# A change to a kernel

A Trainium2 kernel in Tile for eight cores. Each change is traced through the code before it is run; then its result is given, and at the end why.

## The inputs

From the reference program:

~~~python
kernel_name = 'mk_adj_preln_d2_adj_r2_700eb2'
~~~

The reference program's inputs, by name, type and shape, before any split over the cores:

~~~text
x: bfloat16 [6144, 128]
adj: bfloat16 [6144, 6144]
L0_gnn_u: bfloat16 [6144, 2]
L0_gnn_W1: bfloat16 [128, 128]
L0_gnn_b1: bfloat16 [128]
L0_gnn_W2: bfloat16 [128, 128]
L0_gnn_b2: bfloat16 [128]
L0_gnn_Wg: bfloat16 [256, 128]
L0_gnn_bg: bfloat16 [128]
L0_gnn_Wn: bfloat16 [128, 2]
L0_gnn_bn: bfloat16 [2]
L0_gnn_g_in: bfloat16 [128]
L0_gnn_b_in: bfloat16 [128]
L0_gnn_g_out: bfloat16 [128]
L0_gnn_b_out: bfloat16 [128]
L1_gnn_W: bfloat16 [128, 128]
L1_gnn_b: bfloat16 [128]
L1_gnn_a_s: bfloat16 [128, 1]
L1_gnn_a_r: bfloat16 [128, 1]
~~~

## The kernel

This version passes the check below. Lines that stand in the diff are not repeated here, as marked.

~~~python
from concourse import mybir
import concourse.bass as bass
A = mybir.AluOpType
F = mybir.ActivationFunctionType
BF = mybir.dt.bfloat16
F32 = mybir.dt.float32
R8 = ("core_a", "core_b", "hbm")
# ... lines 8 to 13 stand in the diff
    return ap.rearrange("(o d) -> o d", o=1)
def col(ap):
    return ap.rearrange("(d o) -> d o", o=1)
def kernel(tc, ins, outs):
    nc = tc.nc
# ... lines 19 to 313 stand in the diff
~~~

## The check

Each version is built for the chip and then run in the instruction-level simulator with its race detector on. The run must end, and the outputs must be finite and agree with the reference within bounds. A version can fail by a data race, a semaphore race, a deadlock, NaN or inf, wrong values, a read of memory that it has not written, or a refusal by the build. The simulator fills memory that was never written with NaN and refuses most reads of bytes that still belong to an earlier tile. Tile gives a tile its slot at its first write; tiles of one tag take their slots in the order in which the code first writes them, while other ready work may be reordered; a deadlock over slots is found when the kernel is built. The race detector takes semaphore waits and drains, with what follows from them, as order. Queue order serves between TensorE's matmuls and transposes, except in the row-tile case below; on another engine it does not order a compute instruction's write after an earlier compute instruction's read, whatever the distance. It also counts as data races, when nothing orders them, two engines on one PSUM bank and 32-partition quadrant, reads included; two matmuls from different row tiles of one tiling mode into one bank and quadrant; and two Pool instructions in which different Q7 cores both read or both write the same 16 partitions, the cores being counted from each operand's start partition. A wait on an engine's compute instruction covers its earlier compute instructions. Most reads of SBUF or PSUM bytes last written under another tensor's name are refused, padding included.

## Change 1, to the kernel above

~~~diff
--- before.py
+++ after.py
@@ -8,6 +8,7 @@
 NT = 6
 NJ = 48
 HW = 132
+NA = 4
 def input_shard_spec():
     return {"adj": (R8, None), "x": (R8, None), "L0_gnn_u": (R8, None)}
 def row(ap):
@@ -19,295 +20,364 @@
     V, S, T, G, SP = nc.vector, nc.scalar, nc.tensor, nc.gpsimd, nc.sync
     adj, out = ins["adj"], outs[0]
     groups = [list(range(8))]
-    natural = (0, 1)
-    with tc.sbuf_pool(name="const", bufs=1) as cp, tc.sbuf_pool(name="big", bufs=1) as big:
-        early = tc.sbuf_pool(name="early", bufs=1)
-        ea = early.__enter__()
-        def ct(shape, dt, name):
-            return ea.tile(shape, dt, name=name)
+    with tc.sbuf_pool(name="const", bufs=1) as cp, tc.sbuf_pool(name="big", bufs=1) as big, \
+            tc.sbuf_pool(name="ep", bufs=1) as ep, tc.sbuf_pool(name="l1", bufs=3) as l1:
         def kt(shape, dt, name):
             return cp.tile(shape, dt, name=name)
         AT = big.tile([128, NT, NJ, 128], BF, name="AT")
         NM = big.tile([128, NT, NJ, 128], BF, name="NM")
-        zall = big.tile([128, 8, NT, 128], BF, name="zall")
-        hall = big.tile([128, 8, NT, HW], BF, name="hall")
-        hmine = ct([128, NT, HW], BF, "hmine")
-        zmine = ct([128, NT, 128], BF, "zmine")
-        xb = ct([128, NT, 128], BF, "xb")
-        ub = ct([128, NT, 2], BF, "ub")
-        SP.dma_start(out=xb[:], in_=ins["x"][:, :].rearrange("(t p) d -> p t d", p=128))
-        S.dma_start(out=ub[:], in_=ins["L0_gnn_u"][:, :].rearrange("(t p) d -> p t d", p=128))
-        gin = ct([128, 128], BF, "gin")
-        bin_ = ct([128, 128], BF, "bin_")
-        gout = ct([128, 128], BF, "gout")
-        bout = ct([128, 128], BF, "bout")
-        S.dma_start(out=gin[:], in_=ins["L0_gnn_g_in"][:].partition_broadcast(128))
-        S.dma_start(out=bin_[:], in_=ins["L0_gnn_b_in"][:].partition_broadcast(128))
-        wn = ct([128, 2], BF, "wn")
-        S.dma_start(out=wn[:], in_=ins["L0_gnn_Wn"][:, :])
-        bnr = ct([128, 2], BF, "bnr")
-        S.dma_start(out=bnr[:], in_=ins["L0_gnn_bn"][:].partition_broadcast(128))
-        if True:
-            nats = []
-            for it in natural:
-                an = NM[:, 4 + it, :, :]
-                SP.dma_start(out=an, in_=adj[it * 128:(it + 1) * 128, :].rearrange("p (j q) -> p j q", q=128))
-                nats.append(an)
-            w1 = ct([128, 128], BF, "w1")
-            w2 = ct([128, 128], BF, "w2")
-            wg1 = ct([128, 128], BF, "wg1")
-            wg2 = ct([128, 128], BF, "wg2")
-            wl = ct([128, 128], BF, "wl")
-            asr = ct([128, 2], BF, "asr")
-            bl1 = ct([128, 1], BF, "bl1")
-            brow = ct([1, 4, 128], BF, "brow")
-            S.dma_start(out=w1[:], in_=ins["L0_gnn_W1"][:, :])
-            S.dma_start(out=w2[:], in_=ins["L0_gnn_W2"][:, :])
-            S.dma_start(out=wg1[:], in_=ins["L0_gnn_Wg"][0:128, :])
-            S.dma_start(out=wg2[:], in_=ins["L0_gnn_Wg"][128:256, :])
-            S.dma_start(out=wl[:], in_=ins["L1_gnn_W"][:, :])
-            S.dma_start(out=asr[:, 0:1], in_=ins["L1_gnn_a_r"][:, :])
-            S.dma_start(out=asr[:, 1:2], in_=ins["L1_gnn_a_s"][:, :])
-            S.dma_start(out=bl1[:], in_=col(ins["L1_gnn_b"][:]))
-            for k, nm in enumerate(("L0_gnn_b1", "L0_gnn_bg", "L0_gnn_b2", "L1_gnn_b")):
-                S.dma_start(out=brow[:, k, :], in_=row(ins[nm][:]))
-            S.dma_start(out=gout[:], in_=ins["L0_gnn_g_out"][:].partition_broadcast(128))
-            S.dma_start(out=bout[:], in_=ins["L0_gnn_b_out"][:].partition_broadcast(128))
-            ident = kt([128, 128], BF, "ident")
-            ones = kt([128, 128], BF, "ones")
-            mhalf = kt([128, NT], F32, "mhalf")
-            G.memset(ident[:], 0.0)
-            G.affine_select(out=ident[:], in_=ident[:], compare_op=A.not_equal, fill=1.0, base=0,
-                            pattern=[[-1, 128]], channel_multiplier=1)
-            G.memset(ones[:], 1.0)
-            G.memset(mhalf[:], -0.5)
-            zrow = kt([1, 512], BF, "zrow")
-            G.memset(zrow[:], 0.0)
-            with tc.psum_pool(name="pro", bufs=1) as pro, tc.psum_pool(name="ptr", bufs=2) as ptr, \
-                    tc.sbuf_pool(name="wk", bufs=1) as wk:
-                def rstd(dst, var_ap, n):
-                    V.tensor_scalar(out=dst, in0=var_ap, scalar1=1e-5, scalar2=None, op0=A.add)
-                    G.tensor_tensor(out=dst, in0=dst, in1=mhalf[:, 0:n], op=A.pow)
-                def stats(src, n, tag, pool):
-                    st = pool.tile([128, NT, 6], F32, name="st" + tag)
-                    mv = pool.tile([128, NT, 2], F32, name="mv" + tag)
-                    rs = pool.tile([128, NT], F32, name="rs" + tag)
-                    for t in range(n):
-                        V.bn_stats(out=st[:, t, :], in_=src[:, t, :])
-                    for t in range(n):
-                        V.bn_aggr(out=mv[:, t, :], in_=st[:, t, :])
-                    rstd(rs[:, 0:n], mv[:, 0:n, 1], n)
-                    return mv, rs
-                dwn = ct([128, 2, 128], BF, "dwn")
-                V.tensor_scalar(out=dwn[:, 0, :], in0=ident[:], scalar1=wn[:, 1:2], scalar2=None, op0=A.mult)
-                V.tensor_scalar(out=dwn[:, 1, :], in0=ident[:], scalar1=wn[:, 0:1], scalar2=-1.0, op0=A.mult, op1=A.mult)
-                pwd = pro.tile([128, 512], F32, name="pm")
-                T.matmul(pwd[:, 0:128], lhsT=ones[:], rhs=dwn[:, 0, :], start=True, stop=False)
-                T.matmul(pwd[:, 0:128], lhsT=ones[:], rhs=dwn[:, 1, :], start=False, stop=True)
-                wd = ct([128, 128], F32, "wd")
-                V.tensor_copy(out=wd[:], in_=pwd[:, 0:128])
-                uc = wk.tile([128, NT, 2], F32, name="uc")
-                V.tensor_scalar(out=uc[:], in0=ub[:], scalar1=1e-10, scalar2=1.0, op0=A.max, op1=A.min)
-                S.activation(out=uc[:], in_=uc[:], func=F.Ln)
-                V.tensor_scalar(out=uc[:], in0=uc[:], scalar1=-1.0, scalar2=1e-10, op0=A.mult, op1=A.add)
-                S.activation(out=uc[:], in_=uc[:], func=F.Ln)
-                gd = wk.tile([128, NT], F32, name="gd")
-                V.tensor_tensor(out=gd[:], in0=uc[:, :, 0], in1=uc[:, :, 1], op=A.subtract)
-                bnd = wk.tile([128, 1], F32, name="bnd")
-                V.tensor_tensor(out=bnd[:], in0=bnr[:, 1:2], in1=bnr[:, 0:1], op=A.subtract)
-                V.tensor_scalar(out=gd[:], in0=gd[:], scalar1=bnd[:], scalar2=None, op0=A.add)
-                mv1, rs1 = stats(xb, NT, "1", wk)
-                nm1 = wk.tile([128, NT], F32, name="nm1")
-                V.scalar_tensor_tensor(out=nm1[:], in0=mv1[:, :, 0], scalar=-1.0, in1=rs1[:], op0=A.mult, op1=A.mult)
-                h = ct([128, NT, 128], F32, "h")
-                for t in range(NT):
-                    S.activation(out=h[:, t, :], in_=xb[:, t, :], func=F.Relu, scale=rs1[:, t:t + 1], bias=nm1[:, t:t + 1])
-                mv2, rs2 = stats(h, NT, "2", wk)
-                xn = NM[:, 3, 0:12, :].bitcast(F32).rearrange("p (t a) b -> p t (a b)", a=2)
-                for t in range(NT):
-                    V.tensor_scalar(out=xn[:, t, :], in0=h[:, t, :], scalar1=mv2[:, t, 0:1], scalar2=rs2[:, t:t + 1],
-                                    op0=A.subtract, op1=A.mult)
-                V.tensor_tensor(out=xn, in0=xn, in1=gin[:, None, :].to_broadcast([128, NT, 128]), op=A.mult)
-                V.tensor_tensor(out=xn, in0=xn, in1=bin_[:, None, :].to_broadcast([128, NT, 128]), op=A.add)
-                lg = NM[:, 3, 12:24, :].bitcast(F32).rearrange("p (t a) b -> p t (a b)", a=2)
-                dl = wk.tile([128, NT], F32, name="dl")
-                V.tensor_tensor(out=lg, in0=xn, in1=wd[:, None, :].to_broadcast([128, NT, 128]), op=A.mult)
-                V.reduce_sum(out=dl[:], in_=lg, axis=mybir.AxisListType.X)
-                gate = ct([128, NT], F32, "gate")
-                V.tensor_tensor(out=dl[:], in0=dl[:], in1=gd[:], op=A.add)
-                V.tensor_scalar(out=gate[:], in0=dl[:], scalar1=0.0, scalar2=None, op0=A.is_gt)
-                for t in range(NT):
-                    V.tensor_scalar(out=zmine[:, t, :], in0=xn[:, t, :], scalar1=gate[:, t:t + 1], scalar2=None, op0=A.mult)
-                with tc.collective(replica_groups=groups, shared_outs=[zall[:]], sems=1) as cc:
-                    inc = cc.remote_dma_broadcast_einops(zall[:], zmine[:], remote_sem=cc.sems[0],
-                                                         repeat="R p t d -> S p R t d")
-                    cc.wait_inc(cc.sems[0], inc, acquire=[zall[:]])
-                xnb = NM[:, 3, 24:30, :]
-                S.copy(out=xnb, in_=xn)
-                xnT = ct([128, NT, 128], BF, "xnT")
-                pt = ptr.tile([128, 8, 128], BF, name="ptr")
-                for t in range(NT):
-                    T.transpose(pt[:, t, :], xnb[:, t, :], ident[:])
-                S.copy(out=xnT[:], in_=pt[:, 0:NT, :])
-                gdg = NM[:, 3, 30:36, :]
-                for t in range(NT):
-                    G.tensor_scalar(out=gdg[:, t, :], in0=ident[:], scalar1=gate[:, t:t + 1], scalar2=None, op0=A.mult)
-                gbc = ct([128, NT, 128], BF, "gbc")
-                for half in range(2):
-                    pg = pro.tile([128, 512], F32, name="pm")
-                    T.matmul(pg[:, 0:384], lhsT=ones[:], rhs=gdg[:, 3 * half:3 * half + 3, :], start=True, stop=True)
-                    S.copy(out=gbc[:, 3 * half:3 * half + 3, :], in_=pg[:, 0:384])
-                xres = ct([128, NT, 128], F32, "xres")
-                G.tensor_tensor(out=xres[:], in0=xb[:], in1=bout[:, None, :].to_broadcast([128, NT, 128]), op=A.add)
-                rhs1 = ct([128, 3, 128], BF, "rhs1")
-                rhs2 = ct([128, 3, 128], BF, "rhs2")
-                G.tensor_scalar(out=rhs1[:, 0, :], in0=w1[:], scalar1=0.5, scalar2=None, op0=A.mult)
-                G.tensor_copy(out=rhs1[:, 1, :], in_=wg1[:])
-                G.tensor_scalar(out=rhs1[:, 2, :], in0=w1[:], scalar1=0.5, scalar2=None, op0=A.mult)
-                G.tensor_scalar(out=rhs2[:, 0, :], in0=w2[:], scalar1=-0.5, scalar2=None, op0=A.mult)
-                G.tensor_copy(out=rhs2[:, 1, :], in_=wg2[:])
-                G.tensor_scalar(out=rhs2[:, 2, :], in0=w2[:], scalar1=0.5, scalar2=None, op0=A.mult)
-                rb1 = ct([1, 3, 128], BF, "rb1")
-                rb2 = ct([1, 3, 128], BF, "rb2")
-                G.tensor_scalar(out=rb1[:, 0, :], in0=brow[:, 0, :], scalar1=0.5, scalar2=None, op0=A.mult)
-                G.tensor_copy(out=rb1[:, 1, :], in_=brow[:, 1, :])
-                G.tensor_scalar(out=rb1[:, 2, :], in0=brow[:, 0, :], scalar1=0.5, scalar2=None, op0=A.mult)
-                G.tensor_scalar(out=rb2[:, 0, :], in0=brow[:, 2, :], scalar1=-0.5, scalar2=None, op0=A.mult)
-                G.memset(rb2[:, 1, :], 0.0)
-                G.tensor_scalar(out=rb2[:, 2, :], in0=brow[:, 2, :], scalar1=0.5, scalar2=None, op0=A.mult)
-                wcat = ct([128, HW], BF, "wcat")
-                wsb = ct([128, 128], BF, "wsb")
-                bcat = ct([1, HW], BF, "bcat")
-                bsb = ct([1, 128], BF, "bsb")
-                G.memset(wcat[:, 128:130], 0.0)
-                G.memset(bcat[:, 128:130], 1.0)
-                ptw = ptr.tile([128, 8, 128], BF, name="ptr")
-                T.transpose(ptw[:, 0, :], wl[:], ident[:])
-                V.tensor_copy(out=wcat[:, 0:128], in_=ptw[:, 0, :])
-                pa = pro.tile([128, 512], F32, name="pm")
-                T.matmul(pa[:, 0:2], lhsT=wl[:], rhs=asr[:], start=True, stop=True)
-                V.tensor_copy(out=wcat[:, 130:132], in_=pa[:, 0:2])
-                V.tensor_copy(out=wsb[:], in_=pa[:, 1:2].to_broadcast([128, 128]))
-                pb = pro.tile([128, 512], F32, name="pm")
-                T.matmul(pb[0:1, 0:2], lhsT=bl1[:], rhs=asr[:], start=True, stop=True)
-                G.tensor_copy(out=bcat[:, 0:128], in_=brow[:, 3, :])
-                V.tensor_copy(out=bcat[:, 130:132], in_=pb[0:1, 0:2])
-                V.tensor_copy(out=bsb[:], in_=pb[0:1, 1:2].to_broadcast([1, 128]))
-                for it, an in zip(natural, nats):
-                    for b in range(6):
-                        pt = ptr.tile([128, 8, 128], BF, name="ptr")
-                        for k in range(8):
-                            T.transpose(pt[:, k, :], an[:, b * 8 + k, :], ident[:])
-                        if b % 2:
-                            S.copy(out=AT[:, it, b * 8:b * 8 + 8, :], in_=pt[:])
-                        else:
-                            V.tensor_copy(out=AT[:, it, b * 8:b * 8 + 8, :], in_=pt[:])
-        for it in range(NT):
-            if it not in natural:
-                SP.dma_start_transpose(out=AT[:, it, :, :], in_=adj[it * 128:(it + 1) * 128, :])
-        for it in range(NT):
-            V.tensor_scalar(out=NM[:, it, :, :], in0=AT[:, it, :, :], scalar1=0.0, scalar2=-1.0, op0=A.is_gt, op1=A.add)
+        zall = big.tile([128, 8 * NT * 128], BF, name="zall")
+        zv = zall[:].rearrange("p (r t d) -> p r t d", r=8, t=NT)
+        hall = [big.tile([128, 8, NA, HW], BF, name="hallA"), big.tile([128, 8, NT - NA, HW], BF, name="hallB")]
+        hmine = kt([128, NT, HW], BF, "hmine")
+        zmine = kt([128, NT, 128], BF, "zmine")
+        scr = NM[:, 2:4, :, :].rearrange("p a j q -> p (a j q)")
+        pos = [0]
+        def sc(dims, dt):
+            n = 1
+            for d in dims:
+                n *= d
+            w = n * (2 if dt == F32 else 1)
+            ap = scr[:, pos[0]:pos[0] + w]
+            pos[0] += w
+            assert pos[0] <= 2 * NJ * 128
+            if dt == F32:
+                ap = ap.bitcast(F32)
+            if len(dims) == 2:
+                ap = ap.rearrange("p (a b) -> p a b", a=dims[0])
+            return ap
+        xb = sc([NT, 128], BF)
+        ub = kt([128, NT, 2], BF, "ub")
+        gin = sc([128], BF)
+        bin_ = sc([128], BF)
+        wnb = sc([128, 2], BF)
+        bnr = kt([128, 2], BF, "bnr")
+        SP.dma_start(out=xb, in_=ins["x"][:, :].rearrange("(t p) d -> p t d", p=128))
+        SP.dma_start(out=ub[:], in_=ins["L0_gnn_u"][:, :].rearrange("(t p) d -> p t d", p=128))
+        SP.dma_start(out=wnb, in_=ins["L0_gnn_Wn"][:, :].partition_broadcast(128))
+        SP.dma_start(out=gin, in_=ins["L0_gnn_g_in"][:].partition_broadcast(128))
+        SP.dma_start(out=bin_, in_=ins["L0_gnn_b_in"][:].partition_broadcast(128))
+        SP.dma_start(out=bnr[:], in_=ins["L0_gnn_bn"][:].partition_broadcast(128))
+        w1 = sc([128], BF)
+        SP.dma_start(out=w1, in_=ins["L0_gnn_W1"][:, :])
+        an = [NM[:, 4, :, :], NM[:, 5, :, :]]
+        SP.dma_start(out=an[0], in_=adj[0:128, :].rearrange("p (j q) -> p j q", q=128))
+        w2 = sc([128], BF)
+        wg = sc([2, 128], BF)
+        wl = sc([128], BF)
+        asr = kt([128, 2], BF, "asr")
+        bl1 = kt([128, 1], BF, "bl1")
+        brow = kt([1, 4, 128], BF, "brow")
+        gout = kt([128, 128], BF, "gout")
+        bout = sc([128], BF)
+        SP.dma_start(out=w2, in_=ins["L0_gnn_W2"][:, :])
+        SP.dma_start(out=wg, in_=ins["L0_gnn_Wg"][:, :].rearrange("(k p) d -> p k d", p=128))
+        SP.dma_start(out=wl, in_=ins["L1_gnn_W"][:, :])
+        SP.dma_start(out=asr[:, 0:1], in_=ins["L1_gnn_a_r"][:, :])
+        SP.dma_start(out=asr[:, 1:2], in_=ins["L1_gnn_a_s"][:, :])
+        SP.dma_start(out=bl1[:], in_=col(ins["L1_gnn_b"][:]))
+        SP.dma_start(out=gout[:], in_=ins["L0_gnn_g_out"][:].partition_broadcast(128))
+        SP.dma_start(out=an[1], in_=adj[128:256, :].rearrange("p (j q) -> p j q", q=128))
+        SP.dma_start(out=bout, in_=ins["L0_gnn_b_out"][:].partition_broadcast(128))
+        for k, nm in enumerate(("L0_gnn_b1", "L0_gnn_bg", "L0_gnn_b2", "L1_gnn_b")):
+            SP.dma_start(out=brow[:, k, :], in_=row(ins[nm][:]))
+        ident = kt([128, 128], BF, "ident")
+        ones = kt([128, 128], BF, "ones")
+        mhalf = kt([128, NT], F32, "mhalf")
+        zrow = kt([1, 400], BF, "zrow")
+        G.memset(mhalf[:], -0.5)
+        G.memset(ident[:], 0.0)
+        G.affine_select(out=ident[:], in_=ident[:], compare_op=A.not_equal, fill=1.0, base=0,
+                        pattern=[[-1, 128]], channel_multiplier=1)
+        G.memset(ones[:], 1.0)
+        G.memset(zrow[:], 0.0)
+        pv_ = tc.psum_pool(name="pv", bufs=2)
+        pv = pv_.__enter__()
+        pe_ = tc.psum_pool(name="pe", bufs=2)
+        pe = pe_.__enter__()
+        ph_ = tc.psum_pool(name="ph", bufs=1)
+        ph = ph_.__enter__()
+        def rstd(dst, var_ap, n):
+            V.tensor_scalar(out=dst, in0=var_ap, scalar1=1e-5, scalar2=None, op0=A.add)
+            G.tensor_tensor(out=dst, in0=dst, in1=mhalf[:, 0:n], op=A.pow)
+        def stats(src, n, st, mv, rs):
+            for t in range(n):
+                V.bn_stats(out=st[:, t, :], in_=src[:, t, :])
+            for t in range(n):
+                V.bn_aggr(out=mv[:, t, :], in_=st[:, t, :])
+            rstd(rs, mv[:, 0:n, 1], n)
+        wk = lambda n, shape: kt([128] + shape, F32, n)
+        uc = wk("uc", [NT, 2])
+        gd = wk("gd", [NT])
+        cb = wk("cb", [4])
+        st1, mv1, rs1, nm1 = wk("st1", [NT, 6]), wk("mv1", [NT, 2]), wk("rs1", [NT]), wk("nm1", [NT])
+        st2, mv2, rs2 = wk("st2", [NT, 6]), wk("mv2", [NT, 2]), wk("rs2", [NT])
+        dot, gate = wk("dot", [NT]), wk("gate", [NT])
+        gateb = kt([128, NT], BF, "gateb")
+        h = sc([NT, 128], F32)
+        hb = kt([128, NT, 128], BF, "hb")
+        xn = sc([NT, 128], BF)
+        wd = sc([128], F32)
+        wdg = sc([128], F32)
+        junk = sc([128], F32)
+        V.tensor_scalar(out=uc[:], in0=ub[:], scalar1=1e-10, scalar2=1.0, op0=A.max, op1=A.min)
+        S.activation(out=uc[:], in_=uc[:], func=F.Ln)
+        V.tensor_scalar(out=uc[:], in0=uc[:], scalar1=-1.0, scalar2=1e-10, op0=A.mult, op1=A.add)
+        S.activation(out=uc[:], in_=uc[:], func=F.Ln)
+        hv = [slice(0, 3), slice(3, 6)]
+        for s_ in hv:
+            stats(xb[:, s_, :], 3, st1[:, s_, :], mv1[:, s_, :], rs1[:, s_])
+        V.tensor_tensor(out=wd, in0=wnb[:, :, 1], in1=wnb[:, :, 0], op=A.subtract)
+        V.scalar_tensor_tensor(out=wdg, in0=wd, scalar=1.0, in1=gin, op0=A.mult, op1=A.mult, accum_out=cb[:, 0:1])
+        V.scalar_tensor_tensor(out=junk, in0=wd, scalar=1.0, in1=bin_, op0=A.mult, op1=A.mult, accum_out=cb[:, 1:2])
+        for s_ in hv:
+            V.scalar_tensor_tensor(out=nm1[:, s_], in0=mv1[:, s_, 0], scalar=-1.0, in1=rs1[:, s_], op0=A.mult, op1=A.mult)
+            for t in range(s_.start, s_.stop):
+                S.activation(out=h[:, t, :], in_=xb[:, t, :], func=F.Relu, scale=rs1[:, t:t + 1], bias=nm1[:, t:t + 1])
+        V.tensor_tensor(out=gd[:], in0=uc[:, :, 1], in1=uc[:, :, 0], op=A.subtract)
+        V.tensor_tensor(out=cb[:, 2:3], in0=bnr[:, 0:1], in1=bnr[:, 1:2], op=A.subtract)
+        V.tensor_tensor(out=cb[:, 2:3], in0=cb[:, 2:3], in1=cb[:, 1:2], op=A.subtract)
+        V.tensor_scalar(out=gd[:], in0=gd[:], scalar1=cb[:, 2:3], scalar2=None, op0=A.add)
+        V.tensor_scalar(out=cb[:, 3:4], in0=cb[:, 0:1], scalar1=-1.0, scalar2=None, op0=A.mult)
+        for s_ in hv:
+            stats(h[:, s_, :], 3, st2[:, s_, :], mv2[:, s_, :], rs2[:, s_])
+            for t in range(s_.start, s_.stop):
+                V.scalar_tensor_tensor(out=junk, in0=h[:, t, :], scalar=1.0, in1=wdg, op0=A.mult, op1=A.mult,
+                                       accum_out=dot[:, t:t + 1])
+            V.scalar_tensor_tensor(out=dot[:, s_], in0=mv2[:, s_, 0], scalar=cb[:, 3:4], in1=dot[:, s_],
+                                   op0=A.mult, op1=A.add)
+        for s_ in hv:
+            V.tensor_tensor(out=dot[:, s_], in0=dot[:, s_], in1=rs2[:, s_], op=A.mult)
+            V.tensor_tensor(out=gate[:, s_], in0=dot[:, s_], in1=gd[:, s_], op=A.is_gt)
+            for t in range(s_.start, s_.stop):
+                V.tensor_scalar(out=xn[:, t, :], in0=h[:, t, :], scalar1=mv2[:, t, 0:1], scalar2=rs2[:, t:t + 1],
+                                op0=A.subtract, op1=A.mult)
+            V.tensor_tensor(out=xn[:, s_, :], in0=xn[:, s_, :], in1=gin[:, None, :].to_broadcast([128, 3, 128]), op=A.mult)
+            V.tensor_tensor(out=xn[:, s_, :], in0=xn[:, s_, :], in1=bin_[:, None, :].to_broadcast([128, 3, 128]), op=A.add)
+            for t in range(s_.start, s_.stop):
+                V.tensor_scalar(out=zmine[:, t, :], in0=xn[:, t, :], scalar1=gate[:, t:t + 1], scalar2=None, op0=A.mult)
+        with tc.collective(replica_groups=groups, shared_outs=[zall[:]], sems=1) as cc:
+            inc = cc.remote_dma_broadcast_einops(zv, zmine[:], remote_sem=cc.sems[0],
+                                                 repeat="R p t d -> S p R t d")
+            cc.wait_inc(cc.sems[0], inc, acquire=[zall[:]])
+        for it in range(2, NT):
+            SP.dma_start_transpose(out=AT[:, it, :, :], in_=adj[it * 128:(it + 1) * 128, :])
+        rhs1 = kt([128, 3, 128], BF, "rhs1")
+        rhs2 = kt([128, 3, 128], BF, "rhs2")
+        rb = kt([1, 3, 128], BF, "rb")
+        wcat = kt([128, 130], BF, "wcat")
+        wsb = kt([128, 128], BF, "wsb")
+        bcat = kt([1, 130], BF, "bcat")
+        sb0 = kt([128, 1], F32, "sb0")
+        xnT = kt([128, NT, 128], BF, "xnT")
+        gbc = kt([128, NT, 128], BF, "gbc")
         x1 = kt([128, NT, 128], F32, "x1")
+        G.tensor_scalar(out=rhs1[:, 0, :], in0=w1, scalar1=0.5, scalar2=None, op0=A.mult)
+        G.tensor_scalar(out=rhs2[:, 0, :], in0=w2, scalar1=-0.5, scalar2=None, op0=A.mult)
+        G.tensor_copy(out=rhs1[:, 1, :], in_=wg[:, 0, :])
+        G.tensor_copy(out=rhs2[:, 1, :], in_=wg[:, 1, :])
+        G.tensor_copy(out=rhs1[:, 2, :], in_=rhs1[:, 0, :])
+        G.tensor_scalar(out=rhs2[:, 2, :], in0=rhs2[:, 0, :], scalar1=-1.0, scalar2=None, op0=A.mult)
+        G.tensor_tensor(out=x1[:], in0=xb, in1=bout[:, None, :].to_broadcast([128, NT, 128]), op=A.add)
+        G.tensor_tensor(out=rb[:, 0, :], in0=brow[:, 0, :], in1=brow[:, 2, :], op=A.subtract)
+        G.tensor_scalar(out=rb[:, 0, :], in0=rb[:, 0, :], scalar1=0.5, scalar2=None, op0=A.mult)
+        G.tensor_copy(out=rb[:, 1, :], in_=brow[:, 1, :])
+        G.tensor_tensor(out=rb[:, 2, :], in0=brow[:, 0, :], in1=brow[:, 2, :], op=A.add)
+        G.tensor_scalar(out=rb[:, 2, :], in0=rb[:, 2, :], scalar1=0.5, scalar2=None, op0=A.mult)
+        G.memset(wcat[:, 128:129], 0.0)
+        G.memset(bcat[:, 128:129], 1.0)
+        G.tensor_copy(out=bcat[:, 0:128], in_=brow[:, 3, :])
+        S.copy(out=hb[:], in_=h)
+        G.tensor_copy(out=gateb[:], in_=gate[:])
+        with tc.psum_pool(name="ptr", bufs=2) as ptr:
+            pt = ptr.tile([128, 8, 128], BF, name="ptr")
+            for t in range(NT):
+                T.transpose(pt[:, t, :], xn[:, t, :], ident[:])
+            T.transpose(pt[:, 6, :], wl, ident[:])
+            V.tensor_copy(out=xnT[:], in_=pt[:, 0:NT, :])
+            V.tensor_copy(out=wcat[:, 0:128], in_=pt[:, 6, :])
+            for half in range(2):
+                pg = pe.tile([128, 384], F32, name="pq")
+                for t in range(3):
+                    T.matmul(pg[:, t * 128:(t + 1) * 128], lhsT=gateb[:, 3 * half + t:3 * half + t + 1].to_broadcast([128, 128]),
+                             rhs=ident[:], start=True, stop=True)
+                S.copy(out=gbc[:, 3 * half:3 * half + 3, :], in_=pg[:])
+            pa = pe.tile([128, 384], F32, name="pq")
+            T.matmul(pa[:, 0:2], lhsT=wl, rhs=asr[:], start=True, stop=True)
+            T.matmul(pa[:, 2:3], lhsT=bl1[:].to_broadcast([128, 128]), rhs=asr[:, 1:2], start=True, stop=True)
+            T.matmul(pa[0:1, 4:5], lhsT=bl1[:], rhs=asr[:, 0:1], start=True, stop=True)
+            S.copy(out=wcat[:, 129:130], in_=pa[:, 0:1])
+            S.copy(out=wsb[:], in_=pa[:, 1:2].to_broadcast([128, 128]))
+            S.copy(out=sb0[:], in_=pa[:, 2:3])
+            S.copy(out=bcat[:, 129:130], in_=pa[0:1, 4:5])
+            for it in range(2):
+                for b in range(6):
+                    pt = ptr.tile([128, 8, 128], BF, name="ptr")
+                    for k in range(8):
+                        T.transpose(pt[:, k, :], an[it][:, b * 8 + k, :], ident[:])
+                    if b % 2:
+                        S.copy(out=AT[:, it, b * 8:b * 8 + 8, :], in_=pt[:])
+                    else:
+                        V.tensor_copy(out=AT[:, it, b * 8:b * 8 + 8, :], in_=pt[:])
+        pacc_ = tc.psum_pool(name="pacc", bufs=1)
+        pacc = pacc_.__enter__()
         sbc = kt([128, NT, 128], BF, "sbc")
         s025 = kt([128, NT, 128], BF, "s025")
-        with tc.psum_pool(name="pv", bufs=2) as pv, tc.psum_pool(name="pe", bufs=1) as pe, \
-                tc.psum_pool(name="ph", bufs=1) as ph, tc.sbuf_pool(name="ep", bufs=1) as ep:
-            for g in range(2):
-                i0 = 3 * g
-                sl = slice(i0, i0 + 3)
-                v2 = pv.tile([128, 3, 128], F32, name="v2")
-                for t in range(3):
+        stf, mvf, rsf = wk("stf", [2, 6]), wk("mvf", [2, 2]), wk("rsf", [2])
+        stg, mvg, rsg, nmg = wk("stg", [2, 6]), wk("mvg", [2, 2]), wk("rsg", [2]), wk("nmg", [2])
+        def negmask(it):
+            for q in range(3):
+                js = slice(16 * q, 16 * q + 16)
+                V.tensor_scalar(out=NM[:, it, js, :], in0=AT[:, it, js, :], scalar1=0.0, scalar2=-1.0, op0=A.is_gt, op1=A.add)
+        def layer0(i0, split):
+            sl = slice(i0, i0 + 2)
+            v2 = pv.tile([128, 2, 128], F32, name="v2")
+            if split:
+                for t in range(2):
                     for j in range(NJ):
-                        T.matmul(v2[:, t, :], lhsT=zall[:, j // NT, j % NT, :], rhs=AT[:, i0 + t, j, :],
+                        T.matmul(v2[:, t, :], lhsT=zv[:, j // NT, j % NT, :], rhs=AT[:, i0 + t, j, :],
                                  start=(j == 0), stop=(j == NJ - 1))
-                v2b = ep.tile([128, 3, 128], BF, name="v2b")
-                V.tensor_tensor(out=v2b[:], in0=v2[:], in1=gbc[:, sl, :], op=A.mult)
-                pq = pe.tile([128, 3, 512], F32, name="pq")
-                for t in range(3):
-                    T.matmul(pq[:, t, 0:384], lhsT=ones[0:1, :], rhs=rb1[:], start=True, stop=False)
-                    T.matmul(pq[:, t, 0:384], lhsT=ones[0:1, :], rhs=rb2[:], start=False, stop=False)
-                    T.matmul(pq[:, t, 0:384], lhsT=xnT[:, i0 + t, :], rhs=rhs1[:], start=False, stop=False)
-                    T.matmul(pq[:, t, 0:384], lhsT=v2b[:, t, :], rhs=rhs2[:], start=False, stop=True)
-                th = ep.tile([128, 3, 128], F32, name="th")
-                S.activation(out=th[:], in_=pq[:, :, 128:256], func=F.Tanh, scale=0.5)
-                f = ep.tile([128, 3, 128], F32, name="f")
-                V.tensor_tensor(out=f[:], in0=th[:], in1=pq[:, :, 0:128], op=A.mult)
-                V.tensor_tensor(out=f[:], in0=f[:], in1=pq[:, :, 256:384], op=A.add)
-                V.tensor_tensor(out=f[:], in0=f[:], in1=h[:, sl, :], op=A.add)
-                mv, rs = stats(f, 3, "f", ep)
-                y = ep.tile([128, 3, 128], F32, name="y")
-                for t in range(3):
-                    V.tensor_scalar(out=y[:, t, :], in0=f[:, t, :], scalar1=mv[:, t, 0:1], scalar2=rs[:, t:t + 1],
-                                    op0=A.subtract, op1=A.mult)
-                V.tensor_tensor(out=y[:], in0=y[:], in1=gout[:, None, :].to_broadcast([128, 3, 128]), op=A.mult)
-                V.tensor_tensor(out=x1[:, sl, :], in0=y[:], in1=xres[:, sl, :], op=A.add)
-                mv3, rs3 = stats(x1[:, sl, :], 3, "g", ep)
-                nm3 = ep.tile([128, 3], F32, name="nm3")
-                V.scalar_tensor_tensor(out=nm3[:], in0=mv3[:, 0:3, 0], scalar=-1.0, in1=rs3[:, 0:3], op0=A.mult, op1=A.mult)
-                h1 = ep.tile([128, 3, 128], BF, name="h1")
-                for t in range(3):
-                    S.activation(out=h1[:, t, :], in_=x1[:, i0 + t, :], func=F.Relu, scale=rs3[:, t:t + 1], bias=nm3[:, t:t + 1])
-                pht = ph.tile([128, 3, 128], BF, name="pht")
-                for t in range(3):
-                    T.transpose(pht[:, t, :], h1[:, t, :], ident[:])
-                h1T = ep.tile([128, 3, 128], BF, name="h1T")
-                V.tensor_copy(out=h1T[:], in_=pht[:])
-                phh = ph.tile([128, 3, HW], F32, name="phh")
-                for t in range(3):
-                    T.matmul(phh[:, t, :], lhsT=ones[0:1, :], rhs=bcat[:], start=True, stop=False)
-                    T.matmul(phh[:, t, :], lhsT=h1T[:, t, :], rhs=wcat[:], start=False, stop=True)
-                S.copy(out=hmine[:, sl, 0:130], in_=phh[:, :, 0:130])
-                V.tensor_copy(out=hmine[:, sl, 130:131], in_=phh[:, :, 130:131])
-                V.tensor_tensor(out=hmine[:, sl, 131:132], in0=phh[:, :, 130:131], in1=hmine[:, sl, 130:131], op=A.subtract)
-                phs = pe.tile([128, 3, 128], F32, name="phs")
-                T.matmul(phs[:], lhsT=wsb[:], rhs=h1T[:], start=True, stop=False)
-                for t in range(3):
-                    T.matmul(phs[:, t, :], lhsT=bsb[:], rhs=ones[0:1, :], start=False, stop=(t == 2))
-                S.copy(out=sbc[:, sl, :], in_=phs[:])
-            V.tensor_scalar(out=s025[:], in0=sbc[:], scalar1=0.25, scalar2=None, op0=A.mult)
-        with tc.collective(replica_groups=groups, shared_outs=[hall[:]], sems=1) as cc:
-            inc = cc.remote_dma_broadcast_einops(hall[:], hmine[:], remote_sem=cc.sems[0],
-                                                 repeat="R p t d -> S p R t d")
-            cc.wait_inc(cc.sems[0], inc, acquire=[hall[:]])
-        early.__exit__(None, None, None)
-        rneg = kt([128, 8, NT], F32, "rneg")
-        rpos = kt([128, 8, NT], F32, "rpos")
-        V.tensor_tensor(out=rpos[:], in0=hall[:, :, :, 130], in1=hall[:, :, :, 131], op=A.add)
-        V.tensor_scalar(out=rneg[:], in0=rpos[:], scalar1=-1.0, scalar2=None, op0=A.mult)
-        V.tensor_scalar(out=rpos[:], in0=rpos[:], scalar1=1.25, scalar2=None, op0=A.mult)
-        omine = kt([128, NT, 128], BF, "omine")
-        oall = zall
-        CH = 2
-        with tc.psum_pool(name="pacc", bufs=1) as pacc, tc.sbuf_pool(name="l1", bufs=2) as l1:
-            acc = [pacc.tile([128, 3, 129], F32, name="acc%d" % g) for g in range(2)]
-            for g in range(2):
-                T.matmul(acc[g][:], lhsT=zrow[:, 0:128], rhs=zrow[:, 0:387], start=True, stop=False, skip_group_check=True)
-            for c in range(NJ // CH):
-                m = l1.tile([128, NT, CH, 128], BF, name="m")
-                for k in range(CH):
-                    j = c * CH + k
-                    eng = G
-                    eng.tensor_scalar(out=m[:, :, k, :], in0=sbc[:], scalar1=rneg[:, j // NT, j % NT:j % NT + 1],
-                                      scalar2=rpos[:, j // NT, j % NT:j % NT + 1], op0=A.max, op1=A.add)
-                V.tensor_tensor(out=m[:], in0=m[:], in1=s025[:, :, None, :].to_broadcast([128, NT, CH, 128]), op=A.add)
-                V.tensor_tensor(out=m[:], in0=m[:], in1=AT[:, :, c * CH:(c + 1) * CH, :], op=A.mult)
-                p = l1.tile([128, NT, CH, 128], BF, name="p")
-                S.activation(out=p[:], in_=m[:], func=F.Exp, scale=0.8)
-                for k in range(CH):
-                    j = c * CH + k
-                    rhs = hall[:, j // NT, j % NT, 0:129]
-                    for t in range(NT):
-                        T.matmul(acc[t // 3][:, t % 3, :], lhsT=p[:, t, k, :], rhs=rhs, start=False, stop=False, skip_group_check=True)
-                        T.matmul(acc[t // 3][:, t % 3, :], lhsT=NM[:, t, j, :], rhs=rhs, start=False,
-                                 stop=(j == NJ - 1), skip_group_check=True)
-            for g in range(2):
-                rd = l1.tile([128, 3], F32, name="rd")
-                V.reciprocal(out=rd[:], in_=acc[g][:, :, 128])
-                for t in range(3):
-                    V.scalar_tensor_tensor(out=omine[:, 3 * g + t, :], in0=acc[g][:, t, 0:128], scalar=rd[:, t:t + 1],
-                                           in1=x1[:, 3 * g + t, :], op0=A.mult, op1=A.add)
-        with tc.collective(replica_groups=groups, shared_outs=[oall[:]], sems=1) as cc:
-            inc = cc.remote_dma_broadcast_einops(oall[:], omine[:], remote_sem=cc.sems[0],
-                                                 repeat="R p t d -> S p R t d")
-            cc.wait_inc(cc.sems[0], inc, acquire=[oall[:]])
-        SP.dma_start(out=out[:, :].rearrange("(r t p) d -> p r t d", r=8, p=128), in_=oall[:])
+            else:
+                for j in range(NJ):
+                    T.matmul(v2[:], lhsT=zv[:, j // NT, j % NT, :], rhs=AT[:, i0:i0 + 2, j, :],
+                             start=(j == 0), stop=(j == NJ - 1))
+            v2b = ep.tile([128, 2, 128], BF, name="v2b")
+            V.tensor_tensor(out=v2b[:], in0=v2[:], in1=gbc[:, sl, :], op=A.mult)
+            th = ep.tile([128, 2, 128], F32, name="th")
+            f = ep.tile([128, 2, 128], F32, name="f")
+            pqs = []
+            for t in range(2):
+                pq = pe.tile([128, 384], F32, name="pq")
+                pqs.append(pq)
+                T.matmul(pq[:], lhsT=ones[0:1, :], rhs=rb[:], start=True, stop=False)
+                T.matmul(pq[:, 256:384], lhsT=ident[:], rhs=hb[:, i0 + t, :], start=False, stop=False)
+                T.matmul(pq[:], lhsT=xnT[:, i0 + t, :], rhs=rhs1[:], start=False, stop=False)
+            for t in range(2):
+                T.matmul(pqs[t][:], lhsT=v2b[:, t, :], rhs=rhs2[:], start=False, stop=True)
+            for t in range(2):
+                S.activation(out=th[:, t, :], in_=pqs[t][:, 128:256], func=F.Tanh, scale=0.5)
+                V.tensor_tensor(out=f[:, t, :], in0=th[:, t, :], in1=pqs[t][:, 0:128], op=A.mult)
+                V.tensor_tensor(out=f[:, t, :], in0=f[:, t, :], in1=pqs[t][:, 256:384], op=A.add)
+            stats(f, 2, stf, mvf, rsf[:])
+            y = ep.tile([128, 2, 128], F32, name="y")
+            for t in range(2):
+                V.tensor_scalar(out=y[:, t, :], in0=f[:, t, :], scalar1=mvf[:, t, 0:1], scalar2=rsf[:, t:t + 1],
+                                op0=A.subtract, op1=A.mult)
+            V.tensor_tensor(out=y[:], in0=y[:], in1=gout[:, None, :].to_broadcast([128, 2, 128]), op=A.mult)
+            V.tensor_tensor(out=x1[:, sl, :], in0=y[:], in1=x1[:, sl, :], op=A.add)
+            stats(x1[:, sl, :], 2, stg, mvg, rsg[:])
+            V.scalar_tensor_tensor(out=nmg[:], in0=mvg[:, :, 0], scalar=-1.0, in1=rsg[:], op0=A.mult, op1=A.mult)
+            h1 = ep.tile([128, 2, 128], BF, name="h1")
+            for t in range(2):
+                S.activation(out=h1[:, t, :], in_=x1[:, i0 + t, :], func=F.Relu, scale=rsg[:, t:t + 1], bias=nmg[:, t:t + 1])
+            pht = ph.tile([128, 512], F32, name="pht")
+            hT = pht[:, 256:384].bitcast(BF).rearrange("p (t d) -> p t d", t=2)
+            for t in range(2):
+                T.transpose(hT[:, t, :], h1[:, t, :], ident[:])
+            h1T = ep.tile([128, 2, 128], BF, name="h1T")
+            V.tensor_copy(out=h1T[:], in_=hT)
+            phh = ph.tile([128, 2, 130], F32, name="phh")
+            for t in range(2):
+                T.matmul(phh[:, t, :], lhsT=ones[0:1, :], rhs=bcat[:], start=True, stop=False)
+                T.matmul(phh[:, t, :], lhsT=h1T[:, t, :], rhs=wcat[:], start=False, stop=True)
+            T.matmul(pht[:, 0:256], lhsT=wsb[:], rhs=h1T[:], start=True, stop=True)
+            S.copy(out=hmine[:, sl, 0:130], in_=phh[:])
+            V.tensor_tensor(out=hmine[:, sl, 130:131], in0=phh[:, :, 129:130], in1=hmine[:, sl, 129:130], op=A.subtract)
+            S.activation(out=sbc[:, sl, :], in_=pht[:, 0:256].rearrange("p (t d) -> p t d", t=2), func=F.Identity, bias=sb0[:])
+            V.tensor_scalar(out=s025[:, sl, :], in0=sbc[:, sl, :], scalar1=0.25, scalar2=None, op0=A.mult)
+        def exchange(dst, src):
+            with tc.collective(replica_groups=groups, shared_outs=[dst], sems=1) as cc:
+                inc = cc.remote_dma_broadcast_einops(dst, src, remote_sem=cc.sems[0], repeat="R p t d -> S p R t d")
+                cc.wait_inc(cc.sems[0], inc, acquire=[dst])
+        rneg = [kt([128, 8, NA], F32, "rnegA"), kt([128, 8, NT - NA], F32, "rnegB")]
+        rpos = [kt([128, 8, NA], F32, "rposA"), kt([128, 8, NT - NA], F32, "rposB")]
+        def rvec(g):
+            V.tensor_tensor(out=rpos[g][:], in0=hall[g][:, :, :, 129], in1=hall[g][:, :, :, 130], op=A.add)
+            V.tensor_scalar(out=rneg[g][:], in0=rpos[g][:], scalar1=-1.0, scalar2=None, op0=A.mult)
+            V.tensor_scalar(out=rpos[g][:], in0=rpos[g][:], scalar1=1.25, scalar2=None, op0=A.mult)
+        acc = [pacc.tile([128, 3, 129], F32, name="acc%d" % g) for g in range(2)]
+        for g in range(2):
+            T.matmul(acc[g][:], lhsT=zrow[:, 0:128], rhs=zrow[:, 0:387], start=True, stop=False, skip_group_check=True)
+        cnt = [0]
+        def chunk(g, r, t0, nj, i0, ni, last):
+            m = l1.tile([128, 1024], BF, name="m")
+            p = l1.tile([128, 1024], BF, name="p")
+            mv = m[:].rearrange("p (a b q) -> p a b q", a=ni, b=nj)
+            pv4 = p[:].rearrange("p (a b q) -> p a b q", a=ni, b=nj)
+            sl = slice(i0, i0 + ni)
+            ga = NA * g
+            j0 = r * NT + ga + t0
+            for k in range(nj):
+                V.tensor_scalar(out=mv[:, :, k, :], in0=sbc[:, sl, :], scalar1=rneg[g][:, r, t0 + k:t0 + k + 1],
+                                scalar2=rpos[g][:, r, t0 + k:t0 + k + 1], op0=A.max, op1=A.add)
+            eng = V if cnt[0] % 11 in (3, 7, 10) else G
+            cnt[0] += 1
+            eng.tensor_tensor(out=mv, in0=mv, in1=s025[:, sl, None, :].to_broadcast([128, ni, nj, 128]), op=A.add)
+            V.tensor_tensor(out=mv, in0=mv, in1=AT[:, sl, j0:j0 + nj, :], op=A.mult)
+            S.activation(out=p[:], in_=m[:], func=F.Exp, scale=0.8)
+            for k in range(nj):
+                rhs = hall[g][:, r, t0 + k, 0:129]
+                for a in range(ni):
+                    t = i0 + a
+                    T.matmul(acc[t // 3][:, t % 3, :], lhsT=pv4[:, a, k, :], rhs=rhs, start=False, stop=False, skip_group_check=True)
+                    T.matmul(acc[t // 3][:, t % 3, :], lhsT=NM[:, t, j0 + k, :], rhs=rhs, start=False,
+                             stop=last and k == nj - 1, skip_group_check=True)
+        omine = zmine
+        rd = wk("rd", [NT])
+        def finish(i0, ni, dst):
+            for t in range(i0, i0 + ni):
+                V.reciprocal(out=rd[:, t:t + 1], in_=acc[t // 3][:, t % 3, 128:129])
+                V.scalar_tensor_tensor(out=omine[:, t, :], in0=acc[t // 3][:, t % 3, 0:128], scalar=rd[:, t:t + 1],
+                                       in1=x1[:, t, :], op0=A.mult, op1=A.add)
+            ov = dst.rearrange("p (r t d) -> p r t d", r=8, t=ni)
+            exchange(ov, omine[:, i0:i0 + ni, :])
+            orow = out[:, :].rearrange("(r t p) d -> p r t d", r=8, p=128)
+            for t in range(ni):
+                SP.dma_start(out=orow[:, :, i0 + t, :], in_=ov[:, :, t, :])
+        layer0(0, False)
+        negmask(0)
+        negmask(1)
+        layer0(2, False)
+        negmask(2)
+        negmask(3)
+        exchange(hall[0][:], hmine[:, 0:NA, :])
+        layer0(4, True)
+        negmask(4)
+        negmask(5)
+        rvec(0)
+        exchange(hall[1][:], hmine[:, NA:NT, :])
+        for r in range(8):
+            for t0 in (0, 2):
+                chunk(0, r, t0, 2, 0, NA, False)
+        rvec(1)
+        for r in range(8):
+            chunk(1, r, 0, 2, 0, NA, r == 7)
+        finish(0, NA, zall[:, 0:8 * NA * 128])
+        for r in range(8):
+            chunk(0, r, 0, 4, NA, 2, False)
+        for r in range(0, 8, 2):
+            chunk2 = (r, r + 1)
+            m = l1.tile([128, 1024], BF, name="m")
+            p = l1.tile([128, 1024], BF, name="p")
+            sl = slice(NA, NT)
+            mv5 = m[:].rearrange("p (r a b q) -> p r a b q", r=2, a=2, b=2)
+            pv5 = p[:].rearrange("p (r a b q) -> p r a b q", r=2, a=2, b=2)
+            for ri, rr in enumerate(chunk2):
+                for k in range(2):
+                    V.tensor_scalar(out=mv5[:, ri, :, k, :], in0=sbc[:, sl, :], scalar1=rneg[1][:, rr, k:k + 1],
+                                    scalar2=rpos[1][:, rr, k:k + 1], op0=A.max, op1=A.add)
+                G.tensor_tensor(out=mv5[:, ri], in0=mv5[:, ri],
+                                in1=s025[:, sl, None, :].to_broadcast([128, 2, 2, 128]), op=A.add)
+                V.tensor_tensor(out=mv5[:, ri], in0=mv5[:, ri], in1=AT[:, sl, rr * NT + NA:rr * NT + NT, :], op=A.mult)
+            S.activation(out=p[:], in_=m[:], func=F.Exp, scale=0.8)
+            for ri, rr in enumerate(chunk2):
+                for k in range(2):
+                    rhs = hall[1][:, rr, k, 0:129]
+                    for a in range(2):
+                        t = NA + a
+                        T.matmul(acc[1][:, t % 3, :], lhsT=pv5[:, ri, a, k, :], rhs=rhs, start=False, stop=False, skip_group_check=True)
+                        T.matmul(acc[1][:, t % 3, :], lhsT=NM[:, t, rr * NT + NA + k, :], rhs=rhs, start=False,
+                                 stop=(rr == 7 and k == 1), skip_group_check=True)
+        finish(NA, 2, zall[:, 8 * NA * 128:8 * NT * 128])
+        for c in (pacc_, ph_, pe_, pv_):
+            c.__exit__(None, None, None)
~~~

### Trace

1. Diff in order.
- `NA = 4` is added. `HW = 132` stays.
- The `early` pool goes; `ep` (bufs 1) and `l1` (bufs 3) span the kernel.
- `zall` becomes flat with view `zv`. `hall` splits into A (4 tiles) and B (2 tiles).
- Prologue scratch is carved from `NM[:, 2:4]` by `sc`; the loads move to SP.
- The gate comes from `accum_out` dots; `hb`, `gateb`, `rb`, `sb0` are new. `wcat` and `bcat` shrink to 130 columns.
- PSUM pools `pv`, `pe`, `ph`, `ptr`, then `pacc`.
- `layer0` runs in pairs, `exchange` twice for `hall`, `chunk` and `finish` in two row groups.

2. SBUF space. `AT` and `NM` take 73728 B each, `zall` 12288, `hallA` 8448, `hallB` 4224: 172416. The `const` tiles, each rounded up to 32 B, sum to 21280: `hmine` 1600, `zmine` 1536, `brow` 1024, three 256 B tiles, `zrow` 800, `hb` 1536, `rhs1`/`rhs2`/`rb` 2304, `wcat`/`wsb`/`bcat`/`sb0` 864, `xnT`/`gbc` 3072, `x1` 3072, `sbc`/`s025` 3072, and small tiles for the rest. `ep` is 512·3+1024·3 = 4608. `l1` is 3·(2048+2048) = 12288. The total is 210592 against 224 KiB less 16 KiB scratch, about 208 KiB (the Trainium skill, SBUF). It fits with about 2,200 B over.

3. PSUM space. `pv` 2, `pe` 2, `ph` 2 (`pht`, `phh`), `ptr` 2: eight banks. `ptr` closes before `pacc` opens with `acc0` and `acc1`: eight again.

4. Scratch carving. The elements are `xb` 768, `gin`/`bin_` 256, `wnb` 256, `w1`, `w2`, `wl`, `bout` 512, `wg` 256, `h` 1536, `xn` 768, and `wd`, `wdg`, `junk` 768: 5120 of 12288, all inside `NM[:, 2]`. Could `negmask(2)` overwrite live scratch? It follows `layer0(2)`, which reads `hb`, `xnT`, `x1`, not `h` or `xn`; earlier readers are tracked as accesses of the same `NM` tile. `an` sits in `NM[:, 4:6]`, written by `negmask(4)` and `negmask(5)` only after the transposes.

5. Gate arithmetic. Old: Σxn·wd + (uc0−uc1) + (bn1−bn0) > 0. New: `dot` is rs2·(Σh·wdg − mean·Σwdg), compared with uc1−uc0 + bn0−bn1 − Σwd·bin. These agree, taking `accum_out` as the sum of the results. `xn` is now bf16 through three steps, a small rounding growth.

6. Bias sums. `rb` rows hold 0.5(b1−b2), bg and 0.5(b1+b2), equal to the old `rb1`+`rb2`. `hb` enters `pq[:, 256:384]` through `ident`, replacing the addition of `h`. `sb0` gets Σ bl1·a_s on all partitions from `bl1[:].to_broadcast([128, 128])`.

7. PSUM in `layer0`. `start=True` on `pht[:, 0:256]` clears bits only, and needs `h1T`, so the V read of `hT` has ended. In `phh`, the V subtract reads `hmine[:, sl, 129:130]`, which the ScalarE copy of the same bank writes; that orders the two engines. For `pqs[t]`, V takes `th` from the ScalarE read. Each `start=True` of `split` comes after the previous group is complete.

8. Accumulators. `zrow` with `start=True` writes 387 columns per bank; every later matmul has `start=False`. `finish(0, 4)` reads `acc[1]` column block 0 for t=3 before blocks 1 and 2 are finished. Those later matmuls share the bank with V reads, and the tracker serialises same-bank pairs of two engines. Blocks 1 and 2 keep their partial sums since nobody issues another `first_mm`.

9. Chunk loops. First: `chunk(0,0,0,2,0,4)`: j0=0, j=0..1, 4·2·128=1024. Middle: r=3, t0=2, j0=20..21. `chunk(1,7,0,2,0,4,True)`: j0=46..47, stop at k=1. Rows 4..5: `chunk(0,r,0,4,4,2)` gives j=6r..6r+3; the pair loop covers 6r+4, 6r+5 up to 47. All 48 columns are met once per row tile. Tags `m`, `p` rotate over three slots, in the same order each trip.

10. Collectives. Can a peer overwrite `zall` while it is still read here? A peer's `finish` needs `hall[1]` from every core, sent after that core's `layer0(4)` has read `zall`. `omine` reuses `zmine` after its send was read and waited for. Shapes: `ov` is [128, 8, 4, 128], then [128, 8, 2, 128], matching `omine[:, i0:i0 + ni, :]`.

11. Every column of `hmine` before it is sent. The tile is `hmine = kt([128, NT, HW], BF, "hmine")`, with 132 columns. Old writers covered 0:130, `130:131` and `131:132`. New writers are `S.copy(out=hmine[:, sl, 0:130], in_=phh[:])` and the subtract into `hmine[:, sl, 130:131]`. The bf16 head of the a_r score has moved to 129 and its residue to 130. Column 131 has no writer, and no memset of `hmine` exists.

12. Does anything read column 131? `exchange(hall[0][:], hmine[:, 0:NA, :])` takes the full last dimension, so for tiles 0..3 the remote broadcast reads columns 0..131; `hmine[:, NA:NT, :]` does it for tiles 4 and 5. `hall` has pitch 132 too, so lengths match and nothing trims the source. The bytes belong to a `const` tile with its own slot and were never written: NaN fill.

13. Does it reach a value? `rvec` reads columns 129 and 130, the matmul `rhs` reads 0:129. Column 131 of `hall` goes no further, so outputs would stay finite and right. The violation is the DMA's read itself, which the check lists as a failure. Whether the simulator faults a pure copy of such bytes is the remaining uncertainty.

14. Remaining operands: step-0 stationary operands lie within element-step limits, GpSimd touches no PSUM, and Pool operands start at partition 0. Transposes are serialised against the remote sends by the framework.

15. Weighing. The unwritten column is certain on every schedule and is met at the first `hall` exchange; no race, slot or space fault was found before it. The forecast is a read of unwritten memory, with a pass possible only if the copy of an unused NaN column is tolerated.

Verdict before the run: it reads memory that it has not written, or goes out of bounds (chance of passing: 36 in 100).

### Result

The version read memory that it had not written, or went out of bounds.

~~~text
concourse.bass_interp.WorkerFailure: Worker process crashed during simulation: 3 (exit code 1), 4 (exit code 1), 5 (exit code 1), 6 (exit code 1), 7 (exit code 1), 8 (exit code 1)
Worker 3 raised RuntimeError: Attempt to read data for sbuf tensor hmine_111 (id: 11) accessed memory that's partially uninitialized
(The other workers' errors are in this exception's `raised`, and on stderr.)
~~~

## Trying a fix

Steps 11 to 13 found this fault. Worker 3's message names sbuf tensor `hmine_111` (id: 11), the `hmine` tile, "partially uninitialized": column 131 of 132. A repair that keeps the width of the sends must write that column in all six row tiles, since both `hall` exchanges send it.

~~~diff
--- before.py
+++ after.py
@@ -87,4 +87,5 @@
         zrow = kt([1, 400], BF, "zrow")
         G.memset(mhalf[:], -0.5)
+        G.memset(hmine[:, :, HW - 1:HW], 0.0)
         G.memset(ident[:], 0.0)
         G.affine_select(out=ident[:], in_=ident[:], compare_op=A.not_equal, fill=1.0, base=0,
~~~

The memset writes column 131 for all six row tiles, and `layer0` writes 0:130 and 130, so both sends read only written bytes. Shapes, pitch and the 210592 B stay as they are, and the Pool write starts at partition 0. What remains is what the crash hid: the second `hall` exchange, the partial-sum reads in `finish`, semaphore order between exchanges that do not depend on each other, and the bf16 rounding of `xn`. A pass is somewhat likelier than not. Chance of passing: 66 in 100.

The patched version passed the check.

The run confirms that with `G.memset(hmine[:, :, HW - 1:HW], 0.0)` both `hall` exchanges read only written bytes, and that nothing the crash hid fails the check; the patched version was not run on a chip. The patch cures the fault at the cost of one small Pool write, and keeps the whole change. By the code `HW = 131` would be another place to mend, since columns 0 to 130 are all that is used; no run tested it.

## Why change 1 failed

The deciding rule, that a send's read of bytes never written is refused even for a copy, comes from the check's text and the run. Before the change a third write, into `hmine[:, sl, 131:132]`, protected the send: it held the residue that now goes to `130:131`.

On a chip the column would carry leftover bytes into column 131 of `hall`. `rvec` reads only 129 and 130, and the matmuls read `0:129`, so by the code no output depends on it: only the checker objects (not run on a chip).

The trace in hindsight. The forecast was right. Steps 11 and 12 decided it. Step 13's doubt, "Whether the simulator faults a pure copy of such bytes", is settled by the failing run: it does. The patched version passed with step 13's reading of the other columns unchanged.

Step 2 stands: the `const` tiles it lists sum to 19648 B, and the small tiles it does not list, each rounded up to 32 B, sum to 1632 B, which gives its 21280 and its about 2,200 B over. The build's reaching simulation settles that the space sufficed.

Step 4's count stands too: its terms, 768+256+256+512+256+1536+768+768, give 5120, which is less than the 6144 elements of `NM[:, 2]`.

To carry over. When a change narrows what is computed into a staging tile but leaves its width constant, list the writers of every column against the width that the send reads, even for columns no arithmetic uses.
